# A change to a kernel

A Trainium2 kernel in raw Bass. Each change is traced through the code before it is run; then its result is given, and at the end why.

## The inputs

From the reference program:

~~~python
kernel_name = 'mk_conv_preact_d4_conv_nhwc768_r4_c496a2'
~~~

The reference program's inputs, by name, type and shape:

~~~text
x: float32 [16, 14, 14, 192]
L0_conv_Wx: float32 [576, 192]
L0_conv_bx: float32 [576]
L0_conv_Wh: float32 [576, 192]
L0_conv_bh: float32 [576]
L0_conv_Wp: float32 [192, 192]
L1_conv_qkv_w: float32 [192, 576]
L1_conv_qkv_b: float32 [576]
L1_conv_proj_w: float32 [192, 192]
L1_conv_proj_b: float32 [192]
L1_conv_rel_pos_h: float32 [31, 16]
L1_conv_rel_pos_w: float32 [31, 16]
L2_conv_gate_w: float32 [8, 192]
L2_conv_fc1_w: float32 [8, 512, 192]
L2_conv_fc1_b: float32 [8, 512]
L2_conv_fc2_w: float32 [8, 192, 512]
L2_conv_fc2_b: float32 [8, 192]
L2_conv_w1_w: float32 [512, 192]
L2_conv_w1_b: float32 [512]
L2_conv_w3_w: float32 [512, 192]
L2_conv_w3_b: float32 [512]
L2_conv_w2_w: float32 [192, 512]
L2_conv_w2_b: float32 [192]
L3_conv_qkv_w: float32 [576, 192]
L3_conv_qkv_b: float32 [576]
L3_conv_proj_w: float32 [192, 192]
L3_conv_proj_b: float32 [192]
L3_conv_rel_pos_h: float32 [27, 16]
L3_conv_rel_pos_w: float32 [27, 16]
~~~

## The kernel

This version passes the check below. Parts that the changes do not touch are left out, as marked.

~~~python
import numpy as np
import concourse.bass as bass
from concourse import mybir
from contextlib import ExitStack
f32, f32r = mybir.dt.float32, mybir.dt.float32r
bf16, fp16 = mybir.dt.bfloat16, mybir.dt.float16
ALU = mybir.AluOpType
ACT = mybir.ActivationFunctionType
AXIS = mybir.AxisListType
B, H, W, C = 16, 14, 14, 192
T = H * W
N = B * T
CP, CB = 96, 2
HEADS, HD = 12, 16
PAIRS = HEADS // 2
G, GC = 32, C // 32
E, F = 8, 512
FB = F // 128
TB = 2 * T
NT = N // TB
TH = T // 2
# ... lines 22 to 24 left out
class Scope:
    def __init__(self, nc, tag):
        self.nc, self.tag, self.stack, self.sems = nc, tag, ExitStack(), []
# ... lines 28 to 35 left out
    def sb(self, name, shape, dt=f32):
        return self.stack.enter_context(self.nc.sbuf_tensor(f"{self.tag}_{name}", shape, dt))
    def ps(self, name, banks=1):
        return self.stack.enter_context(self.nc.psum_tensor(f"{self.tag}_{name}", [128, banks, 512], f32))
    def sem(self, name):
        self.sems.append(self.nc.alloc_semaphore(f"{self.tag}_{name}"))
# ... lines 42 to 49 stand in the diff
            bufs = {n: s.sb(n, shape) for n, shape in shapes.items()}
        else:
            bufs, at = {}, 0
            for n, shape in shapes.items():
                size = int(np.prod(shape[1:]))
                dims = {f"d{k}": d for k, d in enumerate(shape[1:])}
                names = " ".join(dims)
                bufs[n] = place[:, at:at + size].rearrange(f"p ({names}) -> p {names}", **dims)
                at += size
        self.stats, self.mv, self.dev, self.spread, self.mean_g = (bufs[n] for n in ("stats", "mv", "dev", "spread", "mean_g"))
        self.std, self.rstd, self.shift, self.avg, self.eps, self.xn = (bufs[n] for n in ("std", "rstd", "shift", "avg", "eps", "xn"))
        self.x_in, self.avg_in, self.chan, self.chan2, self.mean_ready, self.var_ready = (
# ... lines 62 to 69 stand in the diff
        for k in range(CB):
            eng.wait_ge(self.low_ready[k], count)
    def load(self, sp, x_dram, group_avg):
        sp.dma_start(self.avg[:, :], group_avg).then_inc(self.avg_in, 16)
        for n, loaded in enumerate(self.x_chunk):
            cols = slice(n * self.CHUNK * T, (n + 1) * self.CHUNK * T)
            for k in range(CB):
                sp.dma_start(self.x(k, cols), x_dram[:, k, cols]).then_inc(loaded, 16)
    def statistics(self, dve, mean_sums):
        dve.memset(self.eps[:, :], EPS).then_inc(self.eps_ready, 1)
        for b in range(B):
            if b % self.CHUNK == 0:
                dve.wait_ge(self.x_chunk[b // self.CHUNK], 16 * CB)
            for k in range(CB):
                dve.bn_stats(self.stats[:, k, b, :], self.x(k, slice(b * T, (b + 1) * T))).then_inc(self.chan, 1)
# ... lines 85 to 91 left out
        dve.tensor_tensor(self.dev[:, :, :], self.mv[:, :, :, 0], self.mean_g[:, :, :], ALU.subtract).then_inc(self.dev_ready, 1)
        dve.wait_ge(self.dev_ready, 1)
# ... lines 94 to 100 stand in the diff
        dve.scalar_tensor_tensor(self.shift[:, :, :].rearrange("p k b -> p (k b)"), self.mean_g[:, :, :].rearrange("p k b -> p (k b)"), -1.0,
                                 self.rstd[:, :, :].rearrange("p k b -> p (k b)"), ALU.mult, ALU.mult).then_inc(self.shift_ready, 1)
        dve.wait_ge(self.shift_ready, 1)
        for b in range(B + 1):
            if b < B:
# ... lines 106 to 115 stand in the diff
        cols = slice(b * T, (b + 1) * T)
        eng.wait_ge(self.xh_ready, CB * b + CB)
# ... lines 118 to 129 stand in the diff
        pe.wait_ge(self.avg_in, 16)
        pe.wait_ge(self.chan2, CB * B)
        pe.matmul(mean_sums, self.avg[:, :], self.mv[:, :, :, 0], start=True, stop=True).then_inc(self.mean_ready, 1)
        pe.wait_ge(self.spread_ready, 1)
        pe.matmul(var_sums, self.avg[:, :], self.spread[:, :, :], start=True, stop=True).then_inc(self.var_ready, 1)
    def scalar(self, act, var_sums, between=None):
        act.wait_ge(self.eps_ready, 1)
        act.wait_ge(self.var_ready, 1)
        act.activation(self.std[:, :, :].rearrange("p k b -> p (k b)"), var_sums, ACT.Sqrt, bias=self.eps[:, :]).then_inc(self.std_ready, 1)
        act.wait_ge(self.shift_ready, 1)
        for b in range(B):
            for k in range(CB):
                cols = slice(b * T, (b + 1) * T)
                act.activation(self.xh[:CP, k, cols], self.x(k, cols), ACT.Identity, scale=self.rstd[:, k, b:b + 1],
                               bias=self.shift[:, k, b:b + 1]).then_inc(self.xh_ready, 1)
# ... lines 145 to 150 left out
def product3(pe, out, wh, wl, xh, xl, start=True, stop=True, blocks=CB):
    terms = [(w, x, k) for k in range(blocks) for w, x in ((wh, xh), (wl, xh), (wh, xl))]
    for n, (w, x, k) in enumerate(terms):
        last = pe.matmul(out, w(k), x(k), start=start and n == 0, stop=stop and n == len(terms) - 1)
    return last
def gru_inputs(nc, x_in, group_avg, x_sb, xh, xl, wx_dram, bx_dram, bh_dram, gates_in, cand_in, ahead):
    with Scope(nc, "gi") as s:
        w = s.sb("w", [CP, CB, 6, 128])
        wh = s.sb("wh", [CP, CB, 6, 128], f32r)
        wl = s.sb("wl", [CP, CB, 6, 128], f32r)
        bx, bh, bias, bias_s = s.sb("bx", [128, 6]), s.sb("bh", [128, 6]), s.sb("bias", [128, 6]), s.sb("bias_s", [128, 6])
        whole = s.sb("whole", [128, 2, TB])
        rest = s.sb("rest", [128, 2, TB])
        ps = s.ps("ps", 4)
        mean_sums, var_sums = (s.ps(n)[:CP, 0, :CB * B] for n in ("mean_sums", "var_sums"))
        norm = GroupNorm(s, lambda k, cols: x_sb[:, k, cols], xh, xl)
# ... lines 167 to 173 left out
        with nc.Block() as block:
            @block.sync
            def _(sp):
                norm.load(sp, x_in, group_avg)
# ... lines 178 to 180 left out
                for dst, src in ahead:
                    sp.dma_start(dst, src).then_inc(ahead_in, 16)
# ... lines 183 to 189 stand in the diff
                        dst = [gates_in[:, :, p, j, 2 * n:2 * n + 2] for p in range(3)]
                        pool.wait_ge(p1, g + 1)
                        pool.tensor_tensor(dst[2], view(rest[:, g % 2, :]), dst[1], ALU.subtract).then_inc(p2, 1)
            @block.tensor
            def _(pe):
                norm.tensor(pe, mean_sums, var_sums)
                pe.wait_ge(wl_ready, 1)
                for n in range(NT):
                    norm.await_images(pe, 2 * n + 2)
# ... lines 199 to 258 left out
        tr, tz, zc, rn, cand, tn, kept, new, half = (s.sb(n, [128, 2, 2 * B]) for n in names)
        ps_r, ps_n, ps_z = s.ps("ps_r", 2), s.ps("ps_n", 2), s.ps("ps_z", 2)
        prep, weights_ready = s.sem("prep"), s.sem("weights_ready")
        most_ready, most_turned, all_ready, spread, scale_ready = (
            s.sem(n) for n in ("most_ready", "most_turned", "all_ready", "spread", "scale_ready"))
# ... lines 264 to 398 left out
        ps = s.ps("ps", 4)
# ... lines 400 to 436 left out
            wh, ident, bhn = s3.sb("wh", [128, CB, 3, 2, 128]), s3.sb("ident", [128, 128]), s3.sb("bhn", [128, 2])
            with Scope(nc, "l0n") as s2:
                xh, xl = s2.sb("xh", [CP, CB, N], f32r), s2.sb("xl", [CP, CB, N], f32r)
# ... lines 440 to 445 left out
HALVES = 2 * B
LANES = 128
BLOCKS = (2 * N + E * (LANES - 1)) // LANES
# ... lines 449 to 453 left out
AT_SHARED = AT_PACKED + NT * 4 * TB
# ... lines 455 to 458 left out
    def __init__(self, nc, s, name, floats):
        self.nc, self.name, self.count = nc, name, 0
        self.base = -(-nc.sbuf_base // 32) * 32
        s.sb(name, [128, floats])
    def place(self, at, *shape, dt=f32):
        self.count += 1
        return self.nc.alloc_sbuf_tensor_at(f"{self.name}_{self.count}", [128, *shape], dt, offset=self.base + 4 * at)
QUADS = HEADS // 4
ROWS = 106
AT_Q, AT_K, AT_V = 4 * N, 6 * N, 8 * N
# ... lines 469 to 472 left out
AT_VS = AT_W + 2 * (QUADS * CB * 128 + CB * C + QUADS * C)
ATTENTION = AT_VS + 2 * B * 2 * 33
def attention_layer(nc, tag, ins, x_in, y_out, qk_dram, rel_dram, sums_dram):
    IMAGES = PAIRS * B
    LAG = 4
    REL = 14
    REL_STEPS = (1, 2, 4, 5, 7, 8, 10, 13, 14, 16, 17, 19, 20, 22)
    S_BANK, R_BANK, T_BANK, O_BANK = 0, 2, 3, 7
    REL0_BANK, V_BANK = 4, 6
    EARLY_V = 16
    LOADS = 12
    with Scope(nc, tag) as s:
        arena = Arena(nc, s, f"{tag}_arena", ATTENTION)
        xh, xl = arena.place(0, CB, N, dt=f32r)[:CP + 1], arena.place(2 * N, CB, N, dt=f32r)[:CP + 1]
# ... lines 487 to 489 left out
        x_raw, q = arena.place(AT_Q, CB, N), arena.place(AT_Q, 2, N, dt=f32r)
# ... lines 491 to 494 left out
        w_raw, at = [], AT_QKB
# ... lines 496 to 498 left out
        pick_raw = arena.place(at, QUADS, 128)[:64]
        xy = arena.place(AT_QKA, CB, N)
        o = arena.place(AT_W, 2, 2, TB)
        at, tail = AT_Q, []
        for part in range(3):
# ... lines 504 to 510 stand in the diff
        for dims in ((QUADS, CB, 128), (CB, C), (QUADS, CB, CP)):
            for part in range(2):
                w_split.append(arena.place(at, *dims, dt=f32r))
                at += int(np.prod(dims))
        wh, wl, wvh, wvl, woh, wol = w_split
        vs = arena.place(AT_VS, 2 * B, 2, 33, dt=f32r)
        const, small = arena.place(AT_VS, T + TH), s.sb("small", [128, CB + 1])
# ... lines 518 to 530 stand in the diff
        rel_summed, rel_high, rel_low = s.sem("rel_summed"), s.sem("rel_high"), s.sem("rel_low")
        v_summed, v_ready, ones_ready, vh_ready, vl_ready = (s.sem(n) for n in "v_summed v_ready ones_ready vh_ready vl_ready".split())
        qk_stored, rel_stored = [s.sem(f"qk{n}_stored") for n in range(QUADS)], s.sem("rel_stored")
        half_in = [s.sem("first_in"), s.sem("second_in")]
        s_summed, mx_ready, mh_ready, ml_ready = (s.sem(n) for n in "s_summed mx_ready mh_ready ml_ready".split())
        x_ready, x_copied, t_summed, p_high, p_ready, pl_ready = (s.sem(n) for n in "x_ready x_copied t_summed p_high p_ready pl_ready".split())
        o_summed, o_ready, o_free = s.sem("o_summed"), s.sem("o_ready"), [s.sem("even_free"), s.sem("odd_free")]
        den_in = [s.sem("even_den_in"), s.sem("odd_den_in")]
        rec_ready, spread_high, spread_low, spread_zero, pick_ready = (s.sem(n) for n in "rec_ready spread_high spread_low spread_zero pick_ready".split())
        spread_summed, hn_ready, oh_ready, ol_ready, y_summed, added, stored = (
            s.sem(n) for n in "spread_summed hn_ready oh_ready ol_ready y_summed added stored".split())
        def qk_of(quad):
            return (qk_a, qk_b, qk_a)[quad]
        def rel_tile(r):
            quad, j = divmod(r, REL)
# ... lines 546 to 555 left out
        rel_of_step = {2 * B * quad + at: REL * (quad + 1) + j for quad in range(QUADS - 1) for j, at in enumerate(REL_STEPS)}
        def first_order(rel, item):
            for j in range(REL):
                rel(j)
                if j % 4 == 3:
                    item(NT + j // 4)
        def last_order(item, value):
            for n in range(2 * NT - 3):
                item(NT + 3 + n)
                if n < 8:
                    for i in range(EARLY_V + 2 * n, EARLY_V + 2 * n + 2):
                        value(i)
# ... lines 568 to 614 stand in the diff
                    slot, row = b // 2 % 2, 64 * (p % 2)
                    cols = slice((b - 1) * T, (b + 1) * T)
                    for head in range(2):
# ... lines 618 to 648 stand in the diff
                for n in range(NT):
                    cols = slice(n * TB, (n + 1) * TB)
                    if n >= 2:
                        sp.wait_ge(rec_ready, n - 1)
                    sp.dma_start(den[:HEADS, n % 2, :], sums_dram[:, cols]).then_inc(den_in[n % 2], 16)
# ... lines 654 to 658 left out
                    sp.wait_ge(added, 2 * m + 2)
                    sp.dma_start(y_out[:, :, m * TB:(m + 1) * TB], xy[:CP, :, m * TB:(m + 1) * TB]).then_inc(stored, 16)
# ... lines 661 to 686 stand in the diff
                        pool.wait_ge(y_summed, 2 * n - 2)
                    pool.tensor_tensor(ol[:, n % 2, :, :], hn[:, n % 2, :, :], oh[:, n % 2, :, :].bitcast(f32), ALU.subtract).then_inc(ol_ready, 1)
            @block.tensor
            def _(pe):
                def item(c):
                    quad, n = divmod(c, NT)
                    cols = slice(n * TB, (n + 1) * TB)
                    if quad == 0:
# ... lines 695 to 708 stand in the diff
                        if r >= 2:
                            pe.wait_ge(rel_low, r - 1)
                    else:
                        pe.wait_ge(rel_low, r)
                    high, low = (qk_of(quad)[:, part, :].rearrange("p (b h w) -> p h w b", b=B, h=H) for part in range(2))
                    for u in range(2):
# ... lines 715 to 718 left out
                        pe.matmul(out, rh[:, n, :], line(high), start=True, stop=False)
                        pe.matmul(out, rl[:, n, :], line(high), start=False, stop=False)
                        last = pe.matmul(out, rh[:, n, :], line(low), start=False, stop=True)
                    last.then_inc(rel_summed, 1)
                def logits_by_query(g):
                    p, b = divmod(g, B)
# ... lines 725 to 731 stand in the diff
                            queries = slice(b * T + half * TH, b * T + (half + 1) * TH)
                            last = pe.matmul(ps[:TH, S_BANK + head, half * T:half * T + T], q[:ROWS, head, queries], k[:ROWS, head, keys],
                                             start=True, stop=True)
                    last.then_inc(s_summed, 1)
                def maxima_to_rows(g):
                    pe.wait_ge(ml_ready, g + 1)
                    if g >= 1:
                        pe.wait_ge(x_copied, g)
                    for n in range(4):
                        last = pe.matmul(ps[64:66, R_BANK, n * TH:n * TH + TH], mt[:TH, n, :], ones_at[:TH, :], start=True, stop=True)
                    last.then_inc(x_ready, 1)
# ... lines 743 to 754 left out
                def weigh_values(g):
                    p, b = divmod(g, B)
                    pe.wait_ge(pl_ready, g + 1)
                    if b % 4 == 0:
                        pe.wait_ge(vl_ready, 4 * p + b // 4 + 1)
                    if g >= 1:
                        pe.wait_ge(o_ready, g)
                    for head in range(2):
                        out = ps[:33, O_BANK, head * T:head * T + T]
                        for keys in range(2):
                            cols = slice(keys * T, keys * T + T)
                            pe.matmul(out, vs[:TH, 2 * b + keys, head, :], ph[:TH, g % 4, head, cols], start=keys == 0, stop=False)
                            last = pe.matmul(out, vs[:TH, 2 * b + keys, head, :], pl[:TH, g % 2, head, cols], start=False, stop=keys == 1)
                    last.then_inc(o_summed, 1)
# ... lines 769 to 775 stand in the diff
                        for i in range(4 * n, 4 * n + 4):
                            value(i)
                pe.wait_ge(item_low, NT)
                pe.wait_ge(rl_ready, 1)
                first_order(rel, item)
                last_order(item, value)
# ... lines 782 to 788 stand in the diff
                    if i < IMAGES:
                        logits_by_query(i)
                    if 1 <= i <= IMAGES:
                        maxima_to_rows(i - 1)
                    if i in rel_of_step:
                        rel(rel_of_step[i])
# ... lines 795 to 798 left out
                pe.wait_ge(wo_low, 1)
                pe.wait_ge(pick_ready, 1)
                pe.wait_ge(spread_zero, 1)
                for n in range(NT + 1):
                    if n < NT:
# ... lines 804 to 806 left out
                        for c in range(QUADS):
                            last = pe.matmul(ps[:, c, :TB], pick[:, c, :], spread[:64, n % 2, :], start=True, stop=True)
                        last.then_inc(spread_summed, 1)
                    if n >= 1:
# ... lines 811 to 814 left out
                        for m in range(CB):
                            product3(pe, ps[:CP, 4 + 2 * (y % 2) + m, :TB], lambda c: woh[:, c, m, :], lambda c: wol[:, c, m, :],
                                     lambda c: oh[:, y % 2, c, :], lambda c: ol[:, y % 2, c, :], blocks=QUADS).then_inc(y_summed, 1)
            @block.scalar
            def _(act):
                def item(c):
# ... lines 821 to 826 stand in the diff
                    if c == 0:
                        act.wait_ge(weights_in, 48)
                    act.wait_ge(item_summed, c + 1)
                    act.activation(qk_of(quad)[:, 0, n * TB:(n + 1) * TB], ps[:, c % 4, :TB], ACT.Copy, scale=signs[:, 0:1]).then_inc(item_high, 1)
                def value(i):
                    act.wait_ge(v_summed, i + 1)
                    act.activation(v[:TH, i, :], ps[:TH, V_BANK + i % 2, :C], ACT.Copy).then_inc(v_ready, 1)
                def rel(r):
                    if r == 0:
                        norm.await_images(act, B)
                    if r >= REL and r % 7 == 0 and r > REL:
                        act.wait_ge(rel_stored, 32 * (r // 7))
                    act.wait_ge(rel_summed, r + 1)
                    act.activation(rel_out(r, 0), rel_sums(r), ACT.Copy).then_inc(rel_high, 1)
# ... lines 841 to 849 left out
                for i in range(IMAGES + 2):
# ... lines 851 to 854 left out
                    if i >= 2:
                        g = i - 2
                        act.wait_ge(t_summed, g + 1)
                        if g >= 4:
                            act.wait_ge(o_summed, g - 3)
# ... lines 860 to 864 left out
                    if i in rel_of_step:
                        rel(rel_of_step[i])
                for n in range(NT + 1):
                    if n < NT:
                        act.wait_ge(rec_ready, n + 1)
                        if n == 0:
# ... lines 871 to 877 stand in the diff
                        if y >= 2:
                            act.wait_ge(y_summed, 2 * y - 2)
                        act.activation(oh[:, y % 2, :, :], hn[:, y % 2, :, :], ACT.Copy).then_inc(oh_ready, 1)
            @block.vector
# ... lines 882 to 887 stand in the diff
                    dve.scalar_tensor_tensor(tile[:, 1, cols], ps[:, c % 4, :TB], signs[:, 0:1], tile[:, 0, cols].bitcast(f32),
                                             ALU.mult, ALU.subtract).then_inc(item_low, 1)
# ... lines 890 to 902 stand in the diff
                    dve.wait_ge(o_summed, g + 1)
                    if b % 2 == 0 and g >= 4:
                        dve.wait_ge(o_free[slot], 48 * (g // 4))
                    dve.tensor_copy(o[:33, slot, :, b % 2 * T:b % 2 * T + T], ps[:33, O_BANK, :TB].rearrange("p (h t) -> p h t", h=2)).then_inc(o_ready, 1)
                norm.statistics(dve, mean_sums)
# ... lines 908 to 952 stand in the diff
                    if n < NT:
                        spread_lows(n)
# ... lines 955 to 957 left out
                        if n == 0:
                            dve.wait_ge(o_free[0], 48 * IMAGES // 4)
                            dve.wait_ge(o_free[1], 48 * IMAGES // 4)
# ... lines 961 to 963 left out
                            dve.tensor_tensor(hn[:, n % 2, c, :], ps[:, c, :TB], o_quad[c][:, n * TB:(n + 1) * TB], ALU.mult).then_inc(hn_ready, 1)
                    if n >= 1:
# ... lines 966 to 972 stand in the diff
                            dve.scalar_tensor_tensor(x, ps[:CP, 4 + 2 * (y % 2) + m, :TB], bias[:, m:m + 1], x, ALU.add, ALU.add).then_inc(added, 1)
# ... lines 974 to 976 left out
def route(nc, ins, x_dram, arena, rows_dram, logits, ident, packed, w13, w2s, wh, wl, w2h, w2l):
    CHUNK, SLOTS = 4, 4
    XA, XB, LA, LB = range(4)
    x = arena.place(0, 2, N)
    xn = arena.place(2 * N, 2, 2, T)
    rows = arena.place(2 * N + 4 * T, SLOTS, 2, 128)
    with Scope(nc, "ro") as s:
        stats, mv = s.sb("stats", [128, 2, B, 6]), s.sb("mv", [128, 2, B, 2])
        mean, dev, spread, std, rstd, shift = (s.sb(n, [128, 2, B]) for n in "mean dev spread std rstd shift".split())
# ... lines 986 to 988 left out
        ps = s.ps("ps", 4)
        mean_sums, var_sums = (s.ps(n)[:, 0, :2 * B] for n in ("mean_sums", "var_sums"))
        x_in, const_in = [s.sem(f"x_in{n}") for n in range(B // CHUNK)], s.sem("const_in")
        chan, chan2, eps_ready, mean_ready, mean_copied, dev_ready, dev2, spread_ready, var_ready = (
            s.sem(n) for n in "chan chan2 eps_ready mean_ready mean_copied dev_ready dev2 spread_ready var_ready".split())
        std_ready, rstd_ready, shift_ready, xn_ready, xh_ready = (
            s.sem(n) for n in "std_ready rstd_ready shift_ready xn_ready xh_ready".split())
# ... lines 996 to 1152 left out
    pe.matmul(out, wh(0), xa, start=True, stop=False)
    pe.matmul(out, wl, xa, start=False, stop=False)
    pe.matmul(out, wh(0), la, start=False, stop=False)
    pe.matmul(out, wh(1), xb, start=False, stop=False)
    return pe.matmul(out, wh(1)[:64], lb[:64], start=False, stop=True)
def mixture(nc, ins, x_dram, y_dram, arena, rows_dram, picked_dram, logits, ident, packed, wh, wl, w2h, w2l):
    GATHERS, OUTS, LAG = 6, 4, 5
# ... lines 1160 to 1167 left out
    at = AT_SHARED
# ... lines 1169 to 1177 left out
        const = s.sb("const", [128, 128 + 2 * BLOCKS + 64 + 25 + 64 + 1 + TH])
# ... lines 1179 to 1187 left out
        m1, m2, km, e2, den, w1, w2 = (s.sb(n, [128, HALVES]) for n in "m1 m2 km e2 den w1 w2".split())
        count, blocks_of, base, ends, base_slot = (s.sb(n, [128, E]) for n in "count blocks_of base ends base_slot".split())
        over_steps, before = s.sb("over_steps", [128, E, 25]), s.sb("before", [128, E, E])
# ... lines 1191 to 1194 left out
        at = 0
# ... lines 1196 to 1200 left out
        ps = s.ps("ps", 8)
# ... lines 1202 to 1205 left out
        const_in, small_in, raw_in = s.sem("const_in"), s.sem("small_in"), [s.sem(f"raw_in{e}") for e in range(E)]
# ... lines 1207 to 1607 left out
                def low(b):
                    dve.wait_ge(bh_ready, b + 1)
                    if b >= 2:
                        dve.wait_ge(up_summed, b - 1)
                    dve.tensor_tensor(bl[:, b % 2, :128], ps_x[:, b % 2, :128], bh[:, b % 2, :128].bitcast(f32), ALU.subtract).then_inc(bl_ready, 1)
                    dve.tensor_tensor(bl[:64, b % 2, 128:], ps_x[:64, b % 2, 128:], bh[:64, b % 2, 128:].bitcast(f32), ALU.subtract).then_inc(bl_ready, 1)
# ... lines 1614 to 1649 left out
        arena = Arena(nc, s, "l2_arena", ARENA)
# ... lines 1651 to 1653 left out
        wh, wl = arena.place(AT_SHARED, 2, 2, F, dt=f32r), arena.place(AT_SHARED + 4 * F, 2, F, dt=f32r)
# ... lines 1655 to 1658 left out
    scratch = {n: nc.dram_tensor(n, sh, f32r if n in ("qk", "rel") else f32, kind="Internal").ap() for n, sh in
               (("x1", [CP, CB, N]), ("x2", [C, N]), ("x3", [C, N]), ("qk", [QUADS, 2, 128, N]), ("rel", [QUADS, 4, 56, N]), ("sums", [HEADS, N]),
                ("rows", [N, 256]), ("picked", [2 * N + BLOCKS * LANES, C]))}
# ... lines 1662 to 1671 left out
    sel = np.zeros((128, T), np.float32)
# ... lines 1673 to 1675 left out
    pick = np.zeros((64, QUADS, 4, 32), np.float32)
    for head in range(HEADS):
# ... lines 1678 to 1682 left out
    rows = wqkv[:, :2 * C].reshape(CB, CP, 2, QUADS, 4, HD)
# ... lines 1684 to 1721 left out
    row = np.arange(128)[:, None]
# ... lines 1723 to 1743 left out
    wh = twice(a["L0_conv_Wh"].reshape(3, C, C).transpose(2, 0, 1))
# ... lines 1745 to 1761 left out
    ins = {k[3:-5]: nc.dram_tensor(k, v.shape, mybir.dt.from_np(v.dtype), kind="ExternalInput").ap() for k, v in arrays.items()}
# ... lines 1763 to 1766 left out
~~~

## The check

Each version is built for the chip and then run in the instruction-level simulator with its race detector on. The run must end, and the outputs must be finite and agree with the reference within bounds. A version can fail by a data race, a semaphore race, a deadlock, NaN or inf, wrong values, a read of memory that it has not written, or a refusal by the build. The simulator fills memory that was never written with NaN and refuses most reads of bytes that still belong to an earlier tile. The race detector takes semaphore waits and drains, with what follows from them, as order. Queue order serves between TensorE's matmuls and transposes, except in the row-tile case below; on another engine it does not order a compute instruction's write after an earlier compute instruction's read, whatever the distance. It also counts as data races, when nothing orders them, two engines on one PSUM bank and 32-partition quadrant, reads included; two matmuls from different row tiles of one tiling mode into one bank and quadrant; and two Pool instructions in which different Q7 cores both read or both write the same 16 partitions, the cores being counted from each operand's start partition. A wait on an engine's compute instruction covers its earlier compute instructions. Most reads of SBUF or PSUM bytes last written under another tensor's name are refused, padding included.

## Change 1, to the kernel above

~~~diff
--- before.py
+++ after.py
@@ -42,8 +42,8 @@
         return self.sems[-1]
 class GroupNorm:
     CHUNK = 4
-    def __init__(self, s, x, xh, xl, one_row=False, place=None):
-        self.x, self.xh, self.xl, self.one_row = x, xh, xl, one_row
+    def __init__(self, s, x, xh, xl, place=None):
+        self.x, self.xh, self.xl = x, xh, xl
         shapes = dict(stats=[CP, CB, B, 6], mv=[CP, CB, B, 2], dev=[CP, CB, B], spread=[CP, CB, B], mean_g=[CP, CB, B],
                       std=[CP, CB, B], rstd=[CP, CB, B], shift=[CP, CB, B], avg=[CP, CP], eps=[CP, 1], xn=[CP, CB, 2, T])
         if place is None:
@@ -62,8 +62,8 @@
             s.sem(n) for n in ("x_in", "avg_in", "chan", "chan2", "mean_ready", "var_ready"))
         self.mean_copied, self.dev_ready, self.dev2, self.spread_ready, self.std_ready, self.rstd_ready = (
             s.sem(n) for n in ("mean_copied", "dev_ready", "dev2", "spread_ready", "std_ready", "rstd_ready"))
-        self.shift_ready, self.xn_ready, self.xh_ready, self.eps_ready, self.row_ready = (
-            s.sem(n) for n in ("shift_ready", "xn_ready", "xh_ready", "eps_ready", "row_ready"))
+        self.shift_ready, self.xn_ready, self.xh_ready, self.eps_ready = (
+            s.sem(n) for n in ("shift_ready", "xn_ready", "xh_ready", "eps_ready"))
         self.low_ready = [s.sem("low0_ready"), s.sem("low1_ready")]
         self.x_chunk = [s.sem(f"x_chunk{n}") for n in range(B // self.CHUNK)]
     def await_images(self, eng, count):
@@ -94,7 +94,7 @@
         dve.tensor_tensor(self.spread[:, :, :], self.dev[:, :, :], self.dev[:, :, :], ALU.mult).then_inc(self.dev2, 1)
         dve.wait_ge(self.dev2, 1)
         dve.tensor_tensor(self.spread[:, :, :], self.spread[:, :, :], self.mv[:, :, :, 1], ALU.add).then_inc(self.spread_ready, 1)
-    def normalize(self, dve, between=None):
+    def normalize(self, dve, between=None, alone=False):
         dve.wait_ge(self.std_ready, 1)
         dve.reciprocal(self.rstd[:, :, :], self.std[:, :, :]).then_inc(self.rstd_ready, 1)
         dve.wait_ge(self.rstd_ready, 1)
@@ -106,10 +106,12 @@
                 if b >= 2:
                     self.await_images(dve, b - 1)
                 for k in (1, 0):
-                    dve.scalar_tensor_tensor(self.xn[:, k, b % 2, :], self.x(k, slice(b * T, (b + 1) * T)), self.rstd[:, k, b:b + 1],
-                                             self.shift[:, k, b:b + 1].to_broadcast([CP, T]), ALU.mult, ALU.add).then_inc(self.xn_ready, 1)
+                    dve.tensor_scalar(self.xn[:, k, b % 2, :], self.x(k, slice(b * T, (b + 1) * T)), self.rstd[:, k, b:b + 1],
+                                      self.shift[:, k, b:b + 1], ALU.mult, ALU.add).then_inc(self.xn_ready, 1)
             if b >= 1:
                 self.low(dve, b - 1, 0)
+                if alone:
+                    self.low(dve, b - 1, 1)
             if between:
                 between(b)
     def low(self, eng, b, k):
@@ -118,12 +120,7 @@
         eng.wait_ge(self.xn_ready, CB * b + CB)
         eng.tensor_tensor(self.xl[:CP, k, cols], self.xn[:, k, b % 2, :], self.xh[:CP, k, cols].bitcast(f32),
                           ALU.subtract).then_inc(self.low_ready[k], 1)
-    def rows(self, pool):
-        if self.one_row:
-            pool.memset(self.xh[CP:CP + 1, :, :].bitcast(f32), 1.0).then_inc(self.row_ready, 1)
-            pool.wait_ge(self.row_ready, 1)
-            pool.memset(self.xl[CP:CP + 1, :, :].bitcast(f32), 0.0).then_inc(self.row_ready, 1)
-    def lows(self, pool):
+    def gpsimd(self, pool):
         for b in range(B):
             self.low(pool, b, 1)
     def tensor(self, pe, mean_sums, var_sums):
@@ -183,7 +180,7 @@
                 sp.wait_ge(ahead_in, 16 * len(ahead))
             @block.gpsimd
             def _(pool):
-                norm.lows(pool)
+                norm.gpsimd(pool)
                 for n in range(NT):
                     for j in range(4):
                         g = n * 4 + j
@@ -504,7 +501,7 @@
             tail.append(arena.place(at, 2, QUADS, TB, dt=f32 if part == 0 else f32r))
             at += 2 * QUADS * TB
         hn, oh, ol = tail
-        den, rec, spread = arena.place(at, 2, TB), arena.place(at + 2 * TB, 2, TB), arena.place(at + 4 * TB, 2, TB, dt=f32r)
+        den, spread = arena.place(at, 2, TB), arena.place(at + 2 * TB, 2, TB, dt=f32r)
         rh, rl = arena.place(AT_REL, 28, 56, dt=f32r), arena.place(AT_REL + 28 * 56, 28, 56, dt=f32r)
         at = AT_W
         w_split = []
@@ -518,13 +515,14 @@
         sel, ident = const[:, :T], const[:, T:]
         bias, signs = small[:CP, :CB], small[:, CB:]
         pick = s.sb("pick", [64, QUADS, 128], f32r)
-        mx, mt, ones_at = s.sb("mx", [128, 2, 4]), s.sb("mt", [128, 4, 2], bf16), s.sb("ones_at", [128, TH], bf16)
+        mt, ones_at = s.sb("mt", [128, 4, 2], bf16), s.sb("ones_at", [128, TH], bf16)
         ps = s.ps("ps", 8)
-        norm = GroupNorm(s, lambda block, cols: x_raw[:CP, block, cols], xh, xl, one_row=True,
+        rec = ps[:HEADS, 3, :TB]
+        norm = GroupNorm(s, lambda block, cols: x_raw[:CP, block, cols], xh, xl,
                          place=v[:CP, EARLY_V:, :].rearrange("p i c -> p (i c)"))
         mean_sums, var_sums = ps[:CP, 0, :CB * B], ps[:CP, 1, :CB * B]
-        ident_ready = s.sem("ident_ready")
-        sel_in, filled, weights_in, rel_in, const_in, x_in_again = s.sem("sel_in"), s.sem("filled"), s.sem("weights_in"), s.sem("rel_in"), s.sem("const_in"), s.sem("x_in_again")
+        ident_ready, row_ready = s.sem("ident_ready"), s.sem("row_ready")
+        pick_in, filled, weights_in, rel_in, const_in, x_in_again = s.sem("pick_in"), s.sem("filled"), s.sem("weights_in"), s.sem("rel_in"), s.sem("const_in"), s.sem("x_in_again")
         w_high, w_low, wv_high, wv_low, wo_high, wo_low, rh_ready, rl_ready = (
             s.sem(n) for n in "w_high w_low wv_high wv_low wo_high wo_low rh_ready rl_ready".split())
         item_summed, item_high, item_low = s.sem("item_summed"), s.sem("item_high"), s.sem("item_low")
@@ -568,47 +566,41 @@
         with nc.Block() as block:
             @block.sync
             def _(sp):
+                sp.dma_start(const[:, :], ins["attention_const"]).then_inc(const_in, 16)
                 norm.load(sp, x_in, ins["group_avg"])
                 sp.dma_start(w_raw[0][:CP + 1], ins[tag + "_wqk"]).then_inc(weights_in, 16)
                 sp.dma_start(w_raw[1][:CP + 1], ins[tag + "_wv"]).then_inc(weights_in, 16)
                 sp.dma_start(small[:, :], ins[tag + "_small"]).then_inc(weights_in, 16)
-                sp.dma_start(const[:, :], ins["attention_const"]).then_inc(const_in, 16)
                 sp.dma_start(w_raw[2][:, :, :], ins[tag + "_rel"]).then_inc(rel_in, 16)
                 sp.dma_start(w_raw[3][:, :, :, :], ins[tag + "_wo"]).then_inc(rel_in, 16)
-                sp.dma_start(pick_raw[:, :, :], ins["pick"]).then_inc(const_in, 16)
-                def store_qk(quad, half):
+                sp.dma_start(pick_raw[:, :, :], ins["pick"]).then_inc(pick_in, 16)
+                def store_qk(quad, half, part):
                     sp.wait_ge(item_low, NT * quad + 4 * half + 4)
                     cols = slice(half * N // 2, (half + 1) * N // 2)
-                    for part in range(2):
-                        sp.dma_start(qk_dram[quad, part, :, cols].bitcast(f32), qk_of(quad)[:, part, cols].bitcast(f32)).then_inc(qk_stored[quad], 16)
+                    sp.dma_start(qk_dram[quad, part, :, cols].bitcast(f32), qk_of(quad)[:, part, cols].bitcast(f32)).then_inc(qk_stored[quad], 16)
                 def store_rel(quad, which):
                     sp.wait_ge(rel_low, REL * quad + 7 * which + 7)
                     for part in range(2):
                         sp.dma_start(rel_dram[quad, 2 * part + which, :, :].bitcast(f32),
                                      rel_tile(REL * quad + 7 * which)[64 * part:64 * part + 56, :].bitcast(f32)).then_inc(rel_stored, 16)
-                def load(p, half):
+                def load(p, half, piece):
                     quad, at = divmod(p, 2)
                     cols = slice(half * N // 2, (half + 1) * N // 2)
-                    if p == 0:
-                        sp.wait_ge(filled, 2)
-                    else:
-                        sp.wait_ge(t_summed, B * (p - 1) + B // 2 * (half + 1))
-                    sp.wait_ge(qk_stored[quad], 64)
-                    sp.wait_ge(rel_stored, 64 * (quad + 1))
-                    def move(dst, row, src):
-                        rows = src.shape[1]
-                        sp.dma_start(dst[row:row + rows, :, cols].bitcast(f32), src[:, :, cols].rearrange("h r n -> r h n").bitcast(f32)).then_inc(half_in[half], 16)
-                    qk = qk_dram[quad].rearrange("c (g h a r) n -> c g a h r n", g=2, h=2, a=2)[:, at]
-                    rel = rel_dram[quad].rearrange("c (g h r) n -> c g h r n", g=2, h=2)[:, at]
-                    for row, part in ((0, 0), (16, 1), (32, 0)):
-                        move(q, row, qk[part, 0])
-                    for row, part in ((0, 0), (16, 0), (32, 1)):
-                        move(k, row, qk[part, 1])
-                    for kind in range(3):
-                        move(q, 48 + 14 * kind, rel[kind])
-                    move(q, 90, rel[3][:, 0:6])
-                    move(q, 98, rel[3][:, 6:14])
-                    sp.dma_start(q[96:98, :, cols].bitcast(f32), k[ROWS:ROWS + 2, :, cols].bitcast(f32)).then_inc(half_in[half], 16)
+                    if piece == 0:
+                        if p == 0:
+                            sp.wait_ge(filled, 2)
+                        else:
+                            sp.wait_ge(t_summed, B * (p - 1) + B // 2 * (half + 1))
+                        sp.wait_ge(qk_stored[quad], 64)
+                    if piece == (0 if p == 0 else 6):
+                        sp.wait_ge(rel_stored, 64 * (quad + 1))
+                    qk = qk_dram[quad].rearrange("c (g h a r) n -> c g a r h n", g=2, h=2, a=2)[:, at]
+                    rel = rel_dram[quad].rearrange("c (g h r) n -> c g r h n", g=2, h=2)[:, at]
+                    dst, row, src = ((q, 0, qk[0, 0]), (q, 16, qk[1, 0]), (q, 32, qk[0, 0]), (k, 0, qk[0, 1]), (k, 16, qk[0, 1]), (k, 32, qk[1, 1]),
+                                     (q, 48, rel[0]), (q, 62, rel[1]), (q, 76, rel[2]), (q, 90, rel[3][0:6]), (q, 98, rel[3][6:14]),
+                                     (q, 96, k[ROWS:ROWS + 2]))[piece]
+                    rows = 2 if piece == 11 else src.shape[0]
+                    sp.dma_start(dst[row:row + rows, :, cols].bitcast(f32), src[:, :, cols].bitcast(f32)).then_inc(half_in[half], 16)
                 def store_products(g):
                     p, b = divmod(g, B)
                     sp.wait_ge(o_ready, g + 1)
@@ -618,31 +610,34 @@
                         sp.dma_start(o_quad[p // 2][row + 32 * head:row + 32 * head + 32, cols], o[0:32, slot, head, :]).then_inc(o_free[slot], 16)
                     sp.dma_start(sums_dram[2 * p:2 * p + 2, cols].rearrange("(a h) n -> a h n", a=1), o[32:33, slot, :, :]).then_inc(o_free[slot], 16)
                 def main_step(i):
-                    if i % B == B // 2 + 1 and i // B + 1 < PAIRS:
-                        load(i // B + 1, 0)
-                    if i % B == 1 and B < i < IMAGES:
-                        load(i // B, 1)
-                    if i >= 2 and (i - 1) in rel_of_step and rel_of_step[i - 1] % 7 == 6:
+                    p, b = divmod(i, B)
+                    if i < IMAGES and p + 1 < PAIRS and 9 <= b < 15:
+                        for piece in (2 * b - 18, 2 * b - 17):
+                            load(p + 1, 0, piece)
+                    if i < IMAGES and p > 0 and 1 <= b < 7:
+                        for piece in (2 * b - 2, 2 * b - 1):
+                            load(p, 1, piece)
+                    if p == 0 and b % 2 == 1:
+                        store_qk(1 + b // 8, b // 4 % 2, b // 2 % 2)
+                    if i - 1 in rel_of_step and rel_of_step[i - 1] % 7 == 6:
                         quad, j = divmod(rel_of_step[i - 1], REL)
                         store_rel(quad, j // 7)
-                    if i == 2 * B + REL_STEPS[-1] + 1:
+                    if i == 2 * B + REL_STEPS[-1] + 2:
                         sp.wait_ge(rel_summed, QUADS * REL)
                         sp.wait_ge(qk_stored[2], 64)
                         sp.dma_start(xy[:CP, :, :], x_in).then_inc(x_in_again, 16)
-                    g = i - LAG
+                    g = i - LAG - 1
                     if g >= 0 and g % 2 == 1:
                         store_products(g)
-                store_qk(0, 0)
-                store_qk(0, 1)
+                for half in range(2):
+                    for part in range(2):
+                        store_qk(0, half, part)
                 store_rel(0, 0)
                 store_rel(0, 1)
-                load(0, 0)
-                store_qk(1, 0)
-                store_qk(1, 1)
-                load(0, 1)
-                store_qk(2, 0)
-                store_qk(2, 1)
-                for i in range(IMAGES + LAG):
+                for half in range(2):
+                    for piece in range(LOADS):
+                        load(0, half, piece)
+                for i in range(IMAGES + LAG + 1):
                     main_step(i)
                 for slot in range(2):
                     sp.wait_ge(o_free[slot], 48 * IMAGES // 4)
@@ -661,26 +656,39 @@
                 sp.wait_ge(stored, 16 * NT)
             @block.gpsimd
             def _(pool):
-                norm.rows(pool)
-                pool.wait_ge(norm.row_ready, 2)
+                pool.memset(xh[CP:CP + 1, 0, :].bitcast(f32), 1.0).then_inc(row_ready, 1)
+                pool.wait_ge(row_ready, 1)
+                pool.wait_ge(const_in, 16)
+                for head in range(2):
+                    pool.tensor_copy(k[:, head, :].rearrange("p (b t) -> p b t", b=B),
+                                     sel.rearrange("p (b t) -> p b t", b=1).to_broadcast([128, B, T])).then_inc(filled, 1)
                 pool.wait_ge(rel_in, 32)
                 split(pool, w_raw[2][:, :, :], rh[:, :, :], rl[:, :, :], rh_ready, rl_ready, 0)
                 split(pool, w_raw[3][:, :, :, :], woh[:, :, :, :], wol[:, :, :, :], wo_high, wo_low, 0)
                 pool.wait_ge(wo_low, 1)
-                norm.lows(pool)
-                pool.wait_ge(const_in, 32)
-                for head in range(2):
-                    pool.tensor_copy(k[:, head, :].rearrange("p (b t) -> p b t", b=B),
-                                     sel.rearrange("p (b t) -> p b t", b=1).to_broadcast([128, B, T])).then_inc(filled, 1)
-                pool.wait_ge(filled, 2)
                 pool.wait_ge(ident_ready, 1)
                 pool.memset(vs[:, :, :, 32:33].bitcast(f32), 1.0).then_inc(ones_ready, 1)
+                pool.wait_ge(ones_ready, 1)
+                def split_values(p, part):
+                    halves = slice(8 * part, 8 * part + 8)
+                    whole = v[:TH, halves, 32 * p:32 * p + 32].rearrange("t i (h d) -> t i h d", h=2)
+                    high, low = vs[:TH, halves, :, 0:HD], vs[:TH, halves, :, HD:2 * HD]
+                    if p:
+                        pool.wait_ge(o_summed, B * (p - 1) + 4 * part + 4)
+                    pool.tensor_copy(high, whole).then_inc(vh_ready, 1)
+                    pool.wait_ge(vh_ready, 4 * p + part + 1)
+                    pool.tensor_tensor(low, whole, high.bitcast(f32), ALU.subtract).then_inc(vl_ready, 1)
+                pool.wait_ge(v_ready, 2 * B)
+                split_values(0, 0)
+                split_values(0, 1)
                 for g in range(IMAGES):
                     pool.wait_ge(p_ready, g + 1)
                     if g >= 2:
                         pool.wait_ge(o_summed, g - 1)
                     pool.tensor_tensor(pl[:TH, g % 2, :, :], p32[:TH, g % 2, :, :], ph[:TH, g % 4, :, :].bitcast(f32),
                                        ALU.subtract).then_inc(pl_ready, 1)
+                    if g % 4 == 2 and g + 6 < IMAGES:
+                        split_values((g + 6) // B, (g + 6) % B // 4)
                 for n in range(NT):
                     pool.wait_ge(oh_ready, n + 1)
                     if n >= 2:
@@ -695,14 +703,23 @@
                         norm.await_images(pe, 2 * n + 2)
                     if c >= 4:
                         pe.wait_ge(item_low, c - 3)
-                    product3(pe, ps[:, c % 4, :TB], lambda b: wh[:CP + 1, quad, b, :], lambda b: wl[:CP + 1, quad, b, :],
-                             lambda b: xh[:, b, cols], lambda b: xl[:, b, cols]).then_inc(item_summed, 1)
+                    for b in range(CB):
+                        rows = CP + 1 - b
+                        pe.matmul(ps[:, c % 4, :TB], wh[:rows, quad, b, :], xh[:rows, b, cols], start=b == 0, stop=False)
+                        pe.matmul(ps[:, c % 4, :TB], wl[:rows, quad, b, :], xh[:rows, b, cols], start=False, stop=False)
+                        last = pe.matmul(ps[:, c % 4, :TB], wh[:CP, quad, b, :], xl[:CP, b, cols], start=False, stop=b == CB - 1)
+                    last.then_inc(item_summed, 1)
                 def value(i):
                     if i >= 2:
                         pe.wait_ge(v_ready, i - 1)
                     tok = slice(i * TH, (i + 1) * TH)
-                    product3(pe, ps[:TH, V_BANK + i % 2, :C], lambda b: xh[:, b, tok], lambda b: xl[:, b, tok],
-                             lambda b: wvh[:CP + 1, b, :], lambda b: wvl[:CP + 1, b, :]).then_inc(v_summed, 1)
+                    out = ps[:TH, V_BANK + i % 2, :C]
+                    for b in range(CB):
+                        rows = CP + 1 - b
+                        pe.matmul(out, xh[:rows, b, tok], wvh[:rows, b, :], start=b == 0, stop=False)
+                        pe.matmul(out, xh[:rows, b, tok], wvl[:rows, b, :], start=False, stop=False)
+                        last = pe.matmul(out, xl[:CP, b, tok], wvh[:CP, b, :], start=False, stop=b == CB - 1)
+                    last.then_inc(v_summed, 1)
                 def rel(r):
                     quad, j = divmod(r, REL)
                     if r < REL:
@@ -725,7 +742,7 @@
                     if b % (B // 2) == 0:
                         pe.wait_ge(half_in[b // (B // 2)], 16 * LOADS * (p + 1))
                     if g >= 1:
-                        pe.wait_ge(mx_ready, g)
+                        pe.wait_ge(ml_ready, g)
                     keys = slice(b * T, (b + 1) * T)
                     for head in range(2):
                         for half in range(2):
@@ -769,7 +786,7 @@
                 norm.tensor(pe, mean_sums, var_sums)
                 pe.wait_ge(w_low, 1)
                 pe.wait_ge(wv_low, 1)
-                pe.wait_ge(norm.row_ready, 2)
+                pe.wait_ge(row_ready, 1)
                 for n in range(NT):
                     item(n)
                     if n < 4:
@@ -782,7 +799,6 @@
                 pe.wait_ge(item_low, QUADS * NT)
                 pe.wait_ge(v_ready, 2 * B)
                 pe.wait_ge(rel_low, REL)
-                pe.wait_ge(const_in, 32)
                 pe.wait_ge(ones_ready, 1)
                 pe.wait_ge(ident_ready, 1)
                 for i in range(IMAGES + LAG):
@@ -821,6 +837,8 @@
                     quad, n = divmod(c, NT)
                     if c == NT:
                         norm.await_images(act, B)
+                        act.wait_ge(wo_low, 1)
+                        act.wait_ge(pick_ready, 1)
                     if c == 2 * NT:
                         act.wait_ge(rel_summed, REL)
                         act.wait_ge(qk_stored[0], 64)
@@ -871,7 +889,7 @@
                             act.wait_ge(spread_zero, 1)
                         if n >= 2:
                             act.wait_ge(spread_summed, n - 1)
-                        act.activation(spread[:HEADS, n % 2, :], rec[:HEADS, n % 2, :], ACT.Copy).then_inc(spread_high, 1)
+                        act.activation(spread[:HEADS, n % 2, :], rec, ACT.Copy).then_inc(spread_high, 1)
                     if n >= 1:
                         y = n - 1
                         act.wait_ge(hn_ready, QUADS * y + QUADS)
@@ -882,6 +900,8 @@
             def _(dve):
                 def item(c):
                     quad, n = divmod(c, NT)
+                    if c == NT:
+                        dve.wait_ge(wo_low, 1)
                     dve.wait_ge(item_high, c + 1)
                     tile = qk_of(quad)
                     cols = slice(n * TB, (n + 1) * TB)
@@ -890,13 +910,6 @@
                 def rel(r):
                     dve.wait_ge(rel_high, r + 1)
                     dve.tensor_tensor(rel_out(r, 64), rel_sums(r), rel_out(r, 0).bitcast(f32), ALU.subtract).then_inc(rel_low, 1)
-                def split_values(p, part):
-                    halves = slice(8 * part, 8 * part + 8)
-                    whole = v[:TH, halves, 32 * p:32 * p + 32].rearrange("t i (h d) -> t i h d", h=2)
-                    high, low = vs[:TH, halves, :, 0:HD], vs[:TH, halves, :, HD:2 * HD]
-                    dve.tensor_tensor(high, whole, whole, ALU.max).then_inc(vh_ready, 1)
-                    dve.wait_ge(vh_ready, 4 * p + part + 1)
-                    dve.tensor_tensor(low, whole, high.bitcast(f32), ALU.subtract).then_inc(vl_ready, 1)
                 def keep_products(g):
                     p, b = divmod(g, B)
                     slot = b // 2 % 2
@@ -908,45 +921,40 @@
                 dve.wait_ge(weights_in, 48)
                 split(dve, w_raw[0][:CP + 1], wh[:CP + 1], wl[:CP + 1], w_high, w_low, 0)
                 split(dve, w_raw[1][:CP + 1], wvh[:CP + 1], wvl[:CP + 1], wv_high, wv_low, 0)
-                dve.wait_ge(const_in, 32)
+                dve.wait_ge(const_in, 16)
+                dve.wait_ge(pick_in, 16)
                 dve.tensor_copy(pick[:, :, :], pick_raw[:, :, :]).then_inc(pick_ready, 1)
                 dve.tensor_copy(ones_at[:TH, :], ident[:TH, :]).then_inc(ident_ready, 1)
-                norm.normalize(dve, lambda b: item(b // 2 - 1) if b >= 2 and b % 2 == 0 and b < B else None)
+                norm.normalize(dve, alone=True, between=lambda b: item(b // 2 - 1) if b >= 2 and b % 2 == 0 and b < B else None)
                 item(NT - 1)
                 norm.await_images(dve, B)
                 first_order(rel, item)
                 last_order(item, lambda i: None)
-                dve.wait_ge(v_ready, 2 * B)
-                dve.wait_ge(ones_ready, 1)
-                split_values(0, 0)
-                split_values(0, 1)
                 for i in range(IMAGES + LAG):
                     if i < IMAGES:
                         dve.wait_ge(s_summed, i + 1)
-                        dve.tensor_reduce(mx[:TH, i % 2, :], ps[:TH, S_BANK:S_BANK + 2, :TB].rearrange("p c (h k) -> p c h k", h=2),
+                        m = ps[:TH, S_BANK, 400:404]
+                        dve.tensor_reduce(m, ps[:TH, S_BANK:S_BANK + 2, :TB].rearrange("p c (h k) -> p c h k", h=2),
                                           AXIS.X, ALU.max).then_inc(mx_ready, 1)
-                        m = mx[:TH, i % 2, :]
                         dve.wait_ge(mx_ready, i + 1)
                         if i >= 1:
                             dve.wait_ge(x_ready, i)
-                        dve.tensor_tensor(mt[:TH, :, 0], m, m, ALU.max).then_inc(mh_ready, 1)
+                        dve.tensor_copy(mt[:TH, :, 0], m).then_inc(mh_ready, 1)
                         dve.wait_ge(mh_ready, i + 1)
                         dve.tensor_tensor(mt[:TH, :, 1], m, mt[:TH, :, 0], ALU.subtract).then_inc(ml_ready, 1)
                     if i >= LAG:
                         keep_products(i - LAG)
                     if i in rel_of_step:
                         rel(rel_of_step[i])
-                    if i % 4 == 2 and i + 6 < IMAGES:
-                        split_values((i + 6) // B, (i + 6) % B // 4)
                 dve.memset(spread[:64, :, :].bitcast(f32), 0.0).then_inc(spread_zero, 1)
                 def reciprocals(n):
                     dve.wait_ge(den_in[n % 2], 16 * (n // 2) + 16)
-                    if n >= 2:
-                        dve.wait_ge(spread_low, n - 1)
-                    dve.reciprocal(rec[:HEADS, n % 2, :], den[:HEADS, n % 2, :]).then_inc(rec_ready, 1)
+                    if n >= 1:
+                        dve.wait_ge(spread_low, n)
+                    dve.reciprocal(rec, den[:HEADS, n % 2, :]).then_inc(rec_ready, 1)
                 def spread_lows(n):
                     dve.wait_ge(spread_high, n + 1)
-                    dve.tensor_tensor(spread[32:32 + HEADS, n % 2, :], rec[:HEADS, n % 2, :], spread[:HEADS, n % 2, :].bitcast(f32),
+                    dve.tensor_tensor(spread[32:32 + HEADS, n % 2, :], rec, spread[:HEADS, n % 2, :].bitcast(f32),
                                       ALU.subtract).then_inc(spread_low, 1)
                 reciprocals(0)
                 for n in range(NT + 1):
@@ -966,7 +974,6 @@
                         y = n - 1
                         if y == 0:
                             dve.wait_ge(x_in_again, 16)
-                            dve.wait_ge(const_in, 32)
                         for m in range(CB):
                             x = xy[:CP, m, y * TB:(y + 1) * TB]
                             dve.wait_ge(y_summed, 2 * y + m + 1)
~~~

### Trace

1. Hunks in order.
- `GroupNorm.__init__`: drops `one_row` and the semaphore member `row_ready`.
- `normalize`: gains `alone`; `xn` comes from `tensor_scalar`; with `alone`, VectorE also runs `low(..., 1)`. `rows` goes, `lows` becomes `gpsimd`.
- Attention buffers: `rec` moves to `ps[:HEADS, 3, :TB]`, `spread` to the old `rec` place, `mx` goes. New `row_ready`, `pick_in`.
- sync: `const` is loaded first; stores and loads are cut into pieces; store lag grows by one.
- gpsimd: ones row, early `k` fill, splits, then `split_values`.
- tensor: block 1 uses 96 rows; `logits_by_query` waits `ml_ready`; `const_in` wait dropped.
- scalar/vector: waits on `wo_low` and `pick_ready` at `c == NT`; maxima in bank 0, columns 400:404; single `rec`.

2. `tensor_scalar(xn, x, rstd[:, k, b:b+1], shift[:, k, b:b+1], mult, add)`: both scalars are fp32 [96,1], so they have the same dtype, as the vector page of the Trainium skill requires of a pair. Both are waited through `rstd_ready` and `shift_ready`. The value is x*rstd+shift, as before. Can `xn` slot b%2 be overwritten early? At b=2, `await_images(dve, 1)` needs both `low_ready` at 1, and both are now raised by VectorE at b=1. At b=15 the count is 14. It closes. `item(b//2-1)` at b=2 needs images 2, raised by `low(dve, 1, ...)` just before, so there is no cycle.

3. Ones row: only `xh[96, 0, :]` is written. Block 0 takes `rows` = 97 for the two `xh` terms, block 1 takes 96, and the `xl` terms take `:CP`. No matmul reads `xh[96,1]` or `xl[96]`. PE waits `row_ready` 1. Whether the packed weights hold the whole bias in block 0 is in left-out host lines.

4. Early `k` fill: `x_raw` spans 4N..6N, `k` 6N..8N, and the norm buffers lie in `v` from 8N on. The fill waits `const_in` 16, whose only DMA is now `const`. The wait `filled 2` before the ones memset is gone, and the memset of `vs` overlays `sel`. Is the read of `sel` ordered? `pool.wait_ge(wo_low, 1)` waits on a later Pool instruction, and such a wait covers the fills. VectorE's read of `ident` is covered by `ident_ready`. Both readers are done before the overwrite.

5. `w_raw` and `pick_raw` start at AT_QKB: 768+384+1568+576+384 = 3680 floats, in the `qk_b` area that quad 1 writes. Pool's lows no longer imply that its splits ended, but ScalarE at `c == NT` waits `wo_low` and `pick_ready`, and VectorE waits `wo_low`. The reads of `w_raw[0]` and `w_raw[1]` precede `w_low` and `wv_low`, waited by PE before any item. Pool needs only `rel_in` and `const_in` from other engines for this, so there is no cycle.

6. `split_values` on Pool. Setup: `ones_ready`, then `v_ready` 32. Calls (0,0), (0,1); g=2 gives (0,2), g=6 (0,3), g=10 (1,0), g=86 (5,3). `vh_ready` waits 4p+part+1, the running number. At g=10 the wait is `o_summed` 4, the last reader of images 0..3, while Pool has already waited 9. PE first needs `vl_ready` 3 at image 8, and it was issued after image 2. VectorE's dropped `v_ready` and `ones_ready` waits: PE still has both before the main loop, and `s_summed` follows it. Operands are SBUF, start partition 0.

7. Maxima in PSUM. The logits fill columns 0:392 of banks 0 and 1; `m` is 400:404 of bank 0, fp32, legal for VectorE. Does PE hit bank 0 while VectorE reads `m`? `logits_by_query(g)` waits `ml_ready` g, after both readers of image g-1. Trip 1: PE logits 1 waits `ml_ready` 1, then `maxima_to_rows(0)` raises `x_ready` 1, which VectorE awaits after reducing image 1. Trip 95 is alike. The next write of `m` follows `s_summed` i+2, which follows `ml_ready` i+1, so the WAR on VectorE is ordered. A matmul with start clears written bits, not data, by the PSUM page of the Trainium skill, and nobody accumulates on `m`. `rel_sums` has its banks in left-out lines; the named constants `R_BANK` 2 and `REL0_BANK` 4 point away from bank 0.

8. Single `rec` in bank 3. HEADS=12, QUADS=3: spread products use banks 0..2, y uses 4..7. `T_BANK` 3 was last read by ScalarE for image 94; `keep_products(95)` waits `o_summed` 96, behind `pl_ready` and `p_ready`, before `reciprocals(0)`. ScalarE reads after `rec_ready` n+1; VectorE rereads after `spread_high` n+1; `reciprocals(n+1)` waits `spread_low` n+1, raised by `spread_lows(n)`, which stands before the left-out lines. The two engines alternate on bank 3. `spread` lies in the old `k` area, free after image 95.

9. Sync stores. `store_qk` at i=1,3,5,7: quad 1, halves 0,0,1,1, parts 0,1,0,1; i=9..15: quad 2 likewise. Each quad gets 4*16=64. Quad 0 is stored before the main loop, so ScalarE's `qk_stored[0]` 64 is met. `xy` load at i=56 waits `rel_summed` 42, whose last tile is step 54.

10. Sync loads. Twelve pieces, LOADS=12, so `half_in` reaches 192 per pair. Rows of q: 0,16,32,48,62,76,90..95,96..97,98..105, disjoint; k 0,16,32. Views: `c g a r h n` at `[:, at]` then `[part, 0/1]` gives r h n, matching dst [rows,2,cols]. Pair p+1 half 0 goes at b=9..14, half 1 at b=1..6 of the next; piece 0 waits `t_summed` and later pieces follow it on the queue. Load 2 piece 6 at i=28 waits `rel_stored` 128; tiles end at step 22, stored at i=23. Load 4 at i=60 needs 192, stored by i=55.

11. Is there a deadlock with the later stores? PE image 16p+8 needs half 1, issued by i=16p+6; the stores before it reach g=16p-1 and need nothing of image 16p+8. `keep_products(24)` at step 28 needs the store of g=21 at i=26; sync at i=25 waits `t_summed` 24, needing steps up to 24, and `keep_products(22)` at step 26 needs the store of g=19 at i=24. ScalarE's `rel(21)` at step 13 needs the store at i=11. All point backward. The last trip i=100 stores g=95.

12. No fault found. Riskiest access: `m` in bank 0 beside PE, closed by `pe.wait_ge(ml_ready, g)`. Left open are the bias packing and `rel_sums`. The forecast is that the version passes.

Verdict before the run: it passes the check (chance of passing: 83 in 100).

### Result

The version passed the check. It also gave the right result on a Trainium2 chip.

## Why change 1 passed

A near version failed with a data race:

~~~text
RaceCondition: Single-core race (core 0)
WRITE(l1_arena_17_20463) without proper synchronization with prior op READ(l1_arena_21_20467) which is Pool instruction #60, but this WRITE is only synchronized with Pool instructions through #58.
Prior Instruction I-20968 :  PL TensorTensor wait:S[l1_wo_high]>=1 out=[dt.float32r@l1_arena_37_20483_set:[[576, 128], [1, 576]]] in=[dt.float32@l1_arena_21_20467_set:[[576, 128], [1, 576]], dt.float32@l1_arena_36_20482_set:[[576, 128], [1, 576]]] op=AluOpType.subtract  update:S[l1_wo_low]++1
[cut]
~~~

From that version to this one:

~~~diff
--- before.py
+++ after.py
@@ -838,4 +838,6 @@
                     if c == NT:
                         norm.await_images(act, B)
+                        act.wait_ge(wo_low, 1)
+                        act.wait_ge(pick_ready, 1)
                     if c == 2 * NT:
                         act.wait_ge(rel_summed, REL)
@@ -899,4 +901,6 @@
                 def item(c):
                     quad, n = divmod(c, NT)
+                    if c == NT:
+                        dve.wait_ge(wo_low, 1)
                     dve.wait_ge(item_high, c + 1)
                     tile = qk_of(quad)
~~~

The easiest place to break is the reuse of the raw weights' bytes by `qk_b`. Before the change Pool ran `norm.lows(pool)` after its splits, so `norm.await_images(act, B)` at `c == NT` also implied that `w_raw[3]` had been read. With `alone=True` VectorE raises both `low_ready` counts and that implication is gone.

`w_raw[3]` occupies floats 2720 to 3295 from `AT_QKB`. Assuming `qk_b` starts there (its placement is not printed), part 0 ends at 3136. So ScalarE's last two items of quad 1 (columns 2352 to 2743 and 2744 to 3135) and VectorE's first both overlap it. The added `act.wait_ge(wo_low, 1)` and `dve.wait_ge(wo_low, 1)` restore the order.

The near version lacks these waits, together with ScalarE's wait on `pick_ready`. Its message names the Pool subtract that updates `l1_wo_low`, reading `l1_arena_21`, against a write to `l1_arena_17`, likely `qk_b`. The writing engine is cut off. Being synchronized only through #58 likely reflects PE's `pe.wait_ge(rl_ready, 1)`. Each wait removed alone was not run.

The deciding rule is from the check: writes over bytes another engine reads need a semaphore order. The message applies it.

The trace in hindsight. Step 5 decided it: it saw that "Pool's lows no longer imply that its splits ended" and named the waits on both engines. Step 12 ranked the PSUM maxima as riskiest, while the near version broke at the place of step 5. Steps 3 (bias packing) and 7 (`rel_sums` banks) rested on left-out lines and said so; step 5 took the placement of `qk_b` from unprinted lines without saying so. The simulator pass settles these for the check; the chip run gave the right result too.

To carry over. When work moves off an engine's queue, list every buffer reuse that a wait on that work ordered implicitly, and check that semaphore waits or drains, with what follows from them, now order each overwriting engine after the last reader.
